# A change to a kernel

A Trainium2 kernel in raw Bass. Each change is traced through the code before it is run; then its result is given, and at the end why.

## The inputs

From the reference program:

~~~python
kernel_name = 'mk_flamingo_gated_d4_seqx_r8_b5ca84'
~~~

The reference program's inputs, by name, type and shape:

~~~text
x: float32 [4, 256, 256]
ctx_1024: float32 [4, 256, 128]
fside_BxSx2_0: float32 [4, 256, 2]
g_xattn: float32 [4]
g_ffn: float32 [4]
L0_xattn_in_proj_w: float32 [256, 128]
L0_xattn_conv_w: float32 [256, 1, 4]
L0_xattn_conv_b: float32 [256]
L0_xattn_x_proj_w: float32 [40, 256]
L0_xattn_dt_proj_w: float32 [256, 8]
L0_xattn_dt_proj_b: float32 [256]
L0_xattn_A_log: float32 [256, 16]
L0_xattn_D: float32 [256]
L0_ffn_gate_weight: float32 [16, 256]
L0_ffn_expert_bias: float32 [16]
L0_ffn_gate_proj: float32 [16, 128, 256]
L0_ffn_up_proj: float32 [16, 128, 256]
L0_ffn_down_proj: float32 [16, 256, 128]
L0_ffn_shared_gate: float32 [128, 256]
L0_ffn_shared_up: float32 [128, 256]
L0_ffn_shared_down: float32 [256, 128]
L1_xattn_in_proj_w: float32 [256, 128]
L1_xattn_conv_w: float32 [256, 4]
L1_xattn_conv_b: float32 [256]
L1_xattn_x_proj_w: float32 [40, 256]
L1_xattn_dt_proj_w: float32 [256, 8]
L1_xattn_dt_proj_b: float32 [256]
L1_xattn_A_log: float32 [256, 16]
L1_xattn_D: float32 [256]
L1_ffn_w_gate_up: float32 [2048, 256]
L1_ffn_w_proj: float32 [256, 1024]
L2_xattn_Wq: float32 [256, 256]
L2_xattn_Wkv: float32 [128, 512]
L2_xattn_Wout: float32 [256, 256]
L2_xattn_bout: float32 [256]
L2_ffn_gate_w: float32 [256, 768]
L2_ffn_up_w: float32 [256, 768]
L2_ffn_down_w: float32 [768, 256]
L2_ffn_gate_scale: float32 [768]
L2_ffn_up_scale: float32 [768]
L2_ffn_down_scale: float32 [256]
L3_xattn_Wq: float32 [128, 128]
L3_xattn_bq: float32 [128]
L3_xattn_Wk: float32 [128, 128]
L3_xattn_bk: float32 [128]
L3_ffn_gate_w: float32 [16, 256]
L3_ffn_w1: float32 [16, 176, 256]
L3_ffn_w2: float32 [16, 256, 176]
L3_ffn_w3: float32 [16, 176, 256]
L3_ffn_sw1: float32 [352, 256]
L3_ffn_sw2: float32 [256, 352]
L3_ffn_sw3: float32 [352, 256]
~~~

## The kernel

This version passes the check below. Parts that the changes do not touch are left out, as marked.

~~~python
from contextlib import ExitStack
import numpy as np
import concourse.bass as bass
from concourse import mybir
ALU = mybir.AluOpType
ACT = mybir.ActivationFunctionType
F32 = mybir.dt.float32
BF16 = mybir.dt.bfloat16
I32 = mybir.dt.int32
AX = mybir.AxisListType
P = 128
BATCH = 4
SEQ = 256
TOK = BATCH * SEQ
NT = TOK // P
DIM = 256
DC = DIM // P
CTX = 128
HALF = TOK // 2
# ... lines 20 to 24 left out
NEXP = 16
HEADS = 32
HD = 8
# ... lines 28 to 31 left out
TWO_PI = 2 * np.pi
# ... lines 33 to 39 left out
for _f in FFN:
    _f["cols"] = _f["units"] * _f["width"]
# ... lines 42 to 49 stand in the diff
for _c, _w in COLS:
    COL_AT[_c] = (_n, _w)
# ... lines 52 to 59 left out
def flamingo(nc, a, out, stop_after):
    with ExitStack() as ctx:
# ... lines 62 to 65 left out
        X = sb("X", [P, NT, DIM])
        Z = sb("Z", [P, NT, DIM])
        ZT = sb("ZT", [P, DC, TOK])
        ctxT = sb("ctxT", [P, TOK])
        cols = sb("cols", [P, NCOLS])
        ident = sb("ident", [P, P])
# ... lines 72 to 76 left out
        WGU = 12672
        W = sb("W", [P, WGU + 6400])
        M = sb("M", [P, 19656])
        N = sb("N", [P, 4096])
        ps = ctx.enter_context(nc.psum_tensor("ps", [P, 8, 512], F32))
        dbl_dram = [nc.dram_tensor(f"dbl_scratch{l}", (2 * NSTATE, TOK), F32, kind="Internal").ap() for l in (0, 1)]
        def col(name):
            at, w = COL_AT[name]
            return cols[:, at:at + w]
        class Region:
            def __init__(self, tensor):
                self.tensor, self.at = tensor, 0
            def take(self, n):
                self.at += n
                assert self.at <= self.tensor.shape[1], self.at
                return self.tensor[:, self.at - n:self.at]
# ... lines 93 to 133 left out
        gscale = m.take(96)
        gscale_b = m.take(48).bitcast(BF16)
# ... lines 136 to 158 stand in the diff
        f8s = m.take(1536 + DIM)
        m = Region(M)
        q3 = m.take(TOK)
        k3 = m.take(TOK)
        e3 = m.take(BATCH * 2 * SEQ).rearrange("p (b q k) -> p b q k", b=BATCH, q=2)
        att3T = m.take(BATCH * 2 * SEQ).rearrange("p (b k q) -> p b k q", b=BATCH, k=2)
# ... lines 165 to 167 left out
        def S(name):
            if name not in sems:
                sems[name] = sem(name)
            return sems[name]
        names = ["ld_x", "ld_ctx", "ld_cols", "ld_mw", "ld_w0", "tanh_done", "dve_chain", "pool_chain", "act_chain",
                 "ln_mv", "ln_rstd", "z_done", "zt_tr", "zt_done",
                 "inproj", "xpad_done", "conv_done", "u_done", "xdbl_ps", "xdbl_done", "dbl_out", "dtps", "sp_in", "sp_abs",
                 "sp_exp", "sp_ln", "delta_done", "du_done", "a_done", "dA_rdy", "dBu_rdy", "h_rdy", "hC_rdy", "y_acc",
                 "taps", "acur", "silu2_done", "dA1_rdy", "dBu1_rdy", "h1_rdy", "hC1_rdy", "y1_acc", "sz_done", "yg_done", "y_tr", "xm_done", "out_done", "bc0", "bc1", "fin",
# ... lines 177 to 183 stand in the diff
            S(n)
        block = ctx.enter_context(nc.Block())
        def ln_vector(dve, link, k):
            for t in range(NT):
                nc.vector.bn_stats(stats[:, t, :], X[:, t, :]).then_inc(S("dve_chain"), 1)
# ... lines 189 to 193 left out
            for t in range(NT):
                nc.vector.tensor_scalar(Z[:, t, :], X[:, t, :], mv[:, t, 0:1], rstd[:, t:t + 1],
                                        ALU.subtract, ALU.mult).then_inc(S("z_done"), 1)
        def ln_gpsimd(pool, link, k):
            pool.wait_ge(S("ln_mv"), NT * (k + 1))
            link(nc.gpsimd.tensor_scalar(vpe[:], mv[:, :, 1], LN_EPS, None, ALU.add))
            nc.gpsimd.tensor_tensor(rstd[:], vpe[:], col("mhalf"), ALU.pow).then_inc(S("ln_rstd"), 1)
# ... lines 201 to 210 left out
        def ln_scalar(act, k, kt):
            for half in range(2):
                for c in range(DC):
                    act.wait_ge(S("zt_tr"), 4 * kt + 2 * half + c + 1)
                    nc.scalar.activation(ZT[:, c, half * HALF:(half + 1) * HALF], ps[:, 4 + 2 * half + c, :],
                                         ACT.Copy).then_inc(S("zt_done"), 1)
# ... lines 217 to 219 left out
        def load_rows(sp, l, n, par):
            for dst, row in ((Bb, n[0]), (Cb, n[1])) if isinstance(n, tuple) else ((Bb, n), (Cb, n + NSTATE)):
                src = dbl_dram[l][row, :] if isinstance(row, int) else dbl_dram[l][bass.ds(row, 1), :]
                src = src.rearrange("(o n) -> o n", o=1) if isinstance(row, int) else src
                sp.dma_start(dst[:, par, :], src.to_broadcast([P, TOK])).then_inc(S(f"bc{par}"), 16)
# ... lines 225 to 421 left out
            def steps(i, first):
                for par in range(2):
                    pool.wait_ge(S(f"bc{par}"), 32 + i * 32)
                    for t in range(2):
                        if not (first and par == 0):
                            pool.wait_ge(S("h_rdy"), i * 4 + 2 * par + t - 1)
                        nc.gpsimd.tensor_tensor(dBu[:, t, :], du[0][:, t, :], Bb[:, par, :],
                                                ALU.mult).then_inc(S("dBu_rdy"), 1)
# ... lines 430 to 434 left out
            def steps(i, first):
                for par in range(2):
                    for t in range(2):
                        g = i * 4 + 2 * par + t
                        dve.wait_ge(S("dA_rdy"), g + 1)
                        dve.wait_ge(S("dBu_rdy"), g + 1)
                        if not (first and par == 0):
                            dve.wait_ge(S("hC_rdy"), g - 1)
                        nc.vector.tensor_tensor_scan(hst[:, t, :], dA[:, t, :], dBu[:, t, :], 0.0,
                                                     ALU.mult, ALU.add).then_inc(S("h_rdy"), 1)
                    dve.wait_ge(S(f"bc{par}"), 32 + i * 32)
                    for t in range(2):
                        g = i * 4 + 2 * par + t
                        dve.wait_ge(S("h_rdy"), g + 1)
                        if not (first and par == 0):
                            dve.wait_ge(S("y_acc"), g - 1)
                        nc.vector.tensor_tensor(hC[:, t, :], hst[:, t, :], Cb[:, par, :],
                                                ALU.mult).then_inc(S("hC_rdy"), 1)
# ... lines 453 to 566 left out
                nc.gpsimd.tensor_tensor(inv[:, par:par + 1], sumsq[:, par:par + 1], col("rms_eps"), ALU.add).then_inc(S("pool_chain"), 1)
                pool.wait_ge(S("pool_chain"), at + 1)
                nc.gpsimd.tensor_tensor(inv[:, par:par + 1], inv[:, par:par + 1], col("mhalf")[:, 0:1],
                                        ALU.pow).then_inc(S("pool_chain"), 1)
# ... lines 571 to 600 left out
            def body(i, par, first):
                t = i * 2 + par
                pe.wait_ge(S("ztt_rdy"), zbase + (t + 1) * per_tile)
                for s in range(nu):
                    if not (first and s < 2):
                        pe.wait_ge(S("h_done"), UNIT_BASE[f] + t * nu + s - 1)
                    for c in range(DC):
                        last = nc.tensor.matmul(ps[:, UBANK[(par * nu + s) % 2], 0:2 * w],
                                                ztt[:, par, c, :], gu[:, c, s, :], start=(c == 0), stop=(c == DC - 1))
                    last.then_inc(S("up_done"), 1)
                    if s < 3 and not first:
                        turn_down(t - 1, 1 - par, nu + s)
                    turn_down(t, par, s)
            def tail(t):
                for s in range(3):
                    turn_down(t, 1, nu + s)
# ... lines 617 to 621 left out
            def evacuate(t, par, s):
                if f == 1 and s == nu + 1:
                    act.wait_ge(S("h_done"), UNIT_BASE[f] + (t + 1) * nu)
                    if not (isinstance(t, int) and t < 2):
                        act.wait_ge(S("inv_done"), t - 1)
                    nc.scalar.activation(square, hidden(f, par)[:, 0:spec["cols"]], ACT.Square, scale=spec["cols"] ** -0.5,
                                         accum_out=sumsq[:, par:par + 1]).then_inc(S("sq_done"), 1)
                for c in slots[s][1]:
                    k = min(P, spec["cols"] - c * P)
                    act.wait_ge(S("tr_done"), CHUNK_BASE[f] + t * nch + c + 1)
                    nc.scalar.activation(hT[0:k, c % 4, :], ps[0:k, TBANK[(par * nch + c) % 2], 0:P],
                                         ACT.Copy).then_inc(S("hT_done"), 1)
            def body(i, par, first):
                t = i * 2 + par
                if f == 0:
                    mamba1_columns(act, t)
                for s in range(nu):
                    act.wait_ge(S("up_done"), UNIT_BASE[f] + t * nu + s + 1)
                    func, scale = (ACT.Tanh, 0.5) if f == 0 else (ACT.Silu, 1.0)
                    nc.scalar.activation(sg[:, (par * nu + s) % 2, 0:w], ps[:, UBANK[(par * nu + s) % 2], 0:w],
                                         func, scale=scale).then_inc(S("silu_done"), 1)
                    if s < 3 and not first:
                        evacuate(t - 1, 1 - par, nu + s)
                    evacuate(t, par, s)
                    if f == 0 and s < 16 and s % 4 < 2:
                        mamba1_scalar(act, t, s)
            def tail(t):
                for s in range(3):
                    evacuate(t, 1, nu + s)
# ... lines 651 to 663 left out
            def body(i, par, first):
                t = i * 2 + par
                for s in range(nu):
                    dve.wait_ge(S("silu_done"), UNIT_BASE[f] + t * nu + s + 1)
                    slot = (par * nu + s) % 2
                    hv = hidden(f, par)[:, s * w:(s + 1) * w]
                    if f == 0:
                        nc.vector.scalar_tensor_tensor(sg[:, slot, 0:w], sg[:, slot, 0:w], 1.0, ps[:, UBANK[slot], 0:w],
                                                       ALU.add, ALU.mult).then_inc(S("silu2_done"), 1)
                        dve.wait_ge(S("silu2_done"), t * nu + s + 1)
                    if f in (0, 3):
                        nc.vector.scalar_tensor_tensor(hv, sg[:, slot, 0:w], cwt[:, par, s:s + 1],
                                                       ps[:, UBANK[slot], w:2 * w], ALU.mult,
                                                       ALU.mult).then_inc(S("h_done"), 1)
                    else:
                        nc.vector.tensor_tensor(hv, sg[:, slot, 0:w], ps[:, UBANK[slot], w:2 * w],
                                                ALU.mult).then_inc(S("h_done"), 1)
                    if s == 2 and not first:
                        update(t - 1, 1 - par)
                    if f == 0 and s:
                        mamba1_vector(dve, t, s - 1)
# ... lines 685 to 723 left out
        def router_vector(dve, link, r):
# ... lines 725 to 759 left out
            else:
# ... lines 761 to 764 left out
                mx = sm[:, 0:NT].rearrange("p (t o) -> p t o", o=1).to_broadcast([P, NT, NEXP])
# ... lines 766 to 769 left out
                rc = sm[:, 2 * NT:3 * NT].rearrange("p (t o) -> p t o", o=1).to_broadcast([P, NT, NEXP])
# ... lines 771 to 773 left out
        def ternary_vector(dve, link):
# ... lines 775 to 787 left out
            nc.vector.tensor_tensor(tq2, wb, tq1, ALU.add).then_inc(S("wq_done"), 1)
        psb = ps[:].rearrange("p b n -> p (b n)").bitcast(BF16).rearrange("p (b n) -> p b n", b=8)
        def ternary_tensor(pe):
            pe.wait_ge(S("wq_done"), 1)
            for bank in range(6):
                for k in range(8):
                    if bank < 4:
                        at = ((bank % 2) * 8 + k) * DIM + (bank // 2) * P
                    else:
                        at = 4096 + (bank - 4) * 1024 + k * P
                    last = nc.tensor.transpose(psb[:, bank, k * P:(k + 1) * P], tq2[:, at:at + P], identb)
                last.then_inc(S("wq_tr"), 1)
        def ternary_scalar(act):
            _, gu, dn = ffn_views(1)
            for bank in range(6):
                act.wait_ge(S("wq_tr"), bank + 1)
                dst = gu[:, bank // 2, :, (bank % 2) * P:(bank % 2 + 1) * P] if bank < 4 else \
                    dn[:, 0:8, (bank - 4) * P:(bank - 3) * P]
                nc.scalar.activation(dst, psb[:, bank, :].rearrange("p (k n) -> p k n", k=8), ACT.Copy).then_inc(S("w1_rdy"), 1)
        def fp8_vector(dve, link):
            dve.wait_ge(S("ld_f2"), 64)
            for at, n, sat, in ((0, 3072, 0), (WGU, 1536, 1536)):
# ... lines 810 to 813 left out
                link(nc.vector.tensor_tensor(w, w, c, ALU.add))
                link(nc.vector.tensor_tensor(w, w, c, ALU.subtract))
                if at == 0:
                    w4 = w.rearrange("p (c n) -> p c n", c=DC)
                    sc_ = f8s[:, 0:1536].rearrange("p (o n) -> p o n", o=1).to_broadcast([P, DC, 1536])
                else:
# ... lines 820 to 825 stand in the diff
            lo = TWO_PI - hi
            magic = 1.5 * 2.0 ** 23
# ... lines 828 to 834 stand in the diff
                link(nc.vector.scalar_tensor_tensor(dst, turns, -lo, dst, ALU.mult, ALU.add))
# ... lines 836 to 854 stand in the diff
                nc.scalar.activation(dst, dst, ACT.Sin).then_inc(S("trig"), 1)
            act.wait_ge(S("ld_a2"), 128)
            for g in range(4):
# ... lines 858 to 863 stand in the diff
                for t in range(2):
# ... lines 865 to 868 left out
            for c in range(2):
                for x, w in enumerate((wk2, wks2)):
                    for half in range(2):
                        last = nc.tensor.matmul(ps[:, 4 * c + 2 * x + half, :], w[:, c * P:(c + 1) * P],
                                                ctxT[:, half * HALF:(half + 1) * HALF], start=True, stop=True)
# ... lines 874 to 880 stand in the diff
                            last = nc.tensor.matmul(ps[:, 4 * c + 2 * x + half, :], w[:, z, c * P:(c + 1) * P],
# ... lines 882 to 997 stand in the diff
            att2 = att.rearrange("p t h n -> p t (h n)")
# ... lines 999 to 1004 left out
            for g in range(4):
                pe.wait_ge(S("att_T"), 2 * (g // 2) + 2)
                for t in range(2):
                    for c in range(DC):
                        last = nc.tensor.matmul(ps[:, 4 + g, t * DIM:(t + 1) * DIM],
                                                ZT[:, c, (2 * g + t) * P:(2 * g + t + 1) * P], wo2[:, c, :],
# ... lines 1011 to 1017 stand in the diff
                    nc.scalar.activation(ZT[:, c, half * HALF:(half + 1) * HALF], ps[:, 2 * half + c, :],
                                         ACT.Copy).then_inc(S("att_T"), 1)
        def attn2_out_vector(dve, link):
# ... lines 1021 to 1027 stand in the diff
                nc.vector.scalar_tensor_tensor(xv, tmp, tanh_g[:, 2:3], xv, ALU.mult, ALU.add).then_inc(S("a2_done"), 1)
                dve.wait_ge(S("a2_done"), g + 1)
        def attn3_tensor(pe):
            pe.wait_ge(S("ld_a3"), 32)
            for x, w in enumerate((wq3, wk3)):
# ... lines 1033 to 1061 left out
        def attn3_scalar(act):
            for x, (dst, bias) in enumerate(((q3, "bq3"), (k3, "bk3"))):
                act.wait_ge(S("qk3"), x + 1)
                nc.scalar.activation(dst, ps[:, 2 * x:2 * x + 2, :].rearrange("p a n -> p (a n)"), ACT.Identity,
                                     bias=col(bias)).then_inc(S("qk3_rdy"), 1)
            for b in range(BATCH):
                act.wait_ge(S("mx3"), b + 1)
                for q in range(2):
                    nc.scalar.activation(e3[:, b, q, :], ps[:, 4 + b, q * SEQ:(q + 1) * SEQ], ACT.Exp,
                                         bias=nm3[:, 2 * b + q:2 * b + q + 1],
# ... lines 1072 to 1075 left out
        def attn3_vector(dve, link):
            for b in range(BATCH):
                dve.wait_ge(S("s3"), b + 1)
                nc.vector.tensor_reduce(nm3[:, 2 * b:2 * b + 2], ps[:, 4 + b, :].rearrange("p (q k) -> p q k", q=2), AX.X,
                                        ALU.max, negate=True).then_inc(S("mx3"), 1)
            for b in range(BATCH):
                dve.wait_ge(S("e3_done"), 2 * b + 2)
                link(nc.vector.reciprocal(rcp3[:, 2 * b:2 * b + 2], sum3[:, 2 * b:2 * b + 2]))
                rc = rcp3[:, 2 * b:2 * b + 2].rearrange("p (q o) -> p q o", o=1).to_broadcast([P, 2, SEQ])
                nc.vector.tensor_tensor(e3[:, b], e3[:, b], rc, ALU.mult).then_inc(S("n3"), 1)
        def attn3_out_vector(dve):
            for b in range(BATCH):
                dve.wait_ge(S("y3"), b + 1)
                xv = X[:, 2 * b:2 * b + 2, :].rearrange("p a n -> p (a n)")
                nc.vector.scalar_tensor_tensor(xv, ps[:, 4 + b, :], tanh_g[:, 3:4], xv, ALU.mult,
                                               ALU.add).then_inc(S("a3_done"), 1)
            dve.wait_ge(S("a3_done"), 4)
        class Link:
            def __init__(self, eng, s):
                self.eng, self.s, self.count = eng, s, 0
            def __call__(self, ins):
                self.count += 1
                ins.then_inc(self.s, 1)
                self.eng.wait_ge(self.s, self.count)
        @block.sync
        def _(sp):
# ... lines 1102 to 1108 left out
            sp.dma_start(ident[:], a["ident"]).then_inc(S("ld_cols"), 16)
            sp.dma_start(X[:], a["x"]).then_inc(S("ld_x"), 16)
# ... lines 1111 to 1117 left out
            _, gu, dn = ffn_views(0)
            sp.dma_start(gu, a["gu0"]).then_inc(S("ld_w0"), 16)
            sp.dma_start(dn, a["dn0"]).then_inc(S("ld_w0"), 16)
            mamba1_sync(sp)
# ... lines 1122 to 1135 stand in the diff
            sp.dma_start(wq3, a["wq3"]).then_inc(S("ld_a3"), 16)
            sp.dma_start(wk3, a["wk3"]).then_inc(S("ld_a3"), 16)
            _, gu, dn = ffn_views(3)
            sp.dma_start(gu, a["gu3"]).then_inc(S("ld_w3"), 16)
            sp.dma_start(dn, a["dn3"]).then_inc(S("ld_w3"), 16)
            sp.wait_ge(S("x_done"), 4 * NT)
            sp.dma_start(out, X[:]).then_inc(S("out_done"), 16)
            sp.wait_ge(S("out_done"), 16)
        @block.scalar
        def _(act):
            act.wait_ge(S("ld_cols"), 32)
            nc.scalar.activation(tanh_g[:], col("tg"), ACT.Tanh).then_inc(S("tanh_done"), 1)
# ... lines 1148 to 1150 left out
            act.wait_ge(S("y_tr"), BATCH)
# ... lines 1152 to 1173 left out
        def _(pool):
# ... lines 1175 to 1192 left out
        def _(pe):
# ... lines 1194 to 1205 left out
            pe.wait_ge(S("xm_done"), 2 * BATCH)
            ternary_tensor(pe)
            pe.wait_ge(S("w1_rdy"), 6)
            ln_tensor(pe, 3, 1)
            ffn_tensor(pe, 1)
            pe.wait_ge(S("x_done"), 2 * NT)
# ... lines 1212 to 1215 left out
            pe.wait_ge(S("a2_done"), 4)
# ... lines 1217 to 1219 left out
            pe.wait_ge(S("x_done"), 3 * NT)
# ... lines 1221 to 1227 left out
        def _(dve):
# ... lines 1229 to 1245 left out
            ln_vector(dve, link, 3)
# ... lines 1247 to 1252 stand in the diff
            fp8_vector(dve, link)
# ... lines 1254 to 1261 left out
def lay_out(i):
    def rows(w):
# ... lines 1264 to 1266 left out
    a["x"] = np.ascontiguousarray(i["x"].reshape(NT, P, DIM).transpose(1, 0, 2))
    a["ctxT"] = np.ascontiguousarray(i["ctx_1024"].reshape(TOK, CTX).T)
    a["ident"] = np.eye(P, dtype=f32)
    chan = np.arange(P)
    parts = {
# ... lines 1272 to 1281 stand in the diff
        n = f"L{l}_xattn_"
        two = lambda v: v.reshape(2, P, -1).transpose(1, 0, 2).reshape(P, -1)
        parts[f"conv_w{l}"] = two(i[n + "conv_w"].reshape(DIM, DCONV))
        parts[f"conv_b{l}"] = two(i[n + "conv_b"])
        parts[f"dt_b{l}"] = two(i[n + "dt_proj_b"])
# ... lines 1287 to 1304 left out
    a["dn0"] = rows(d0)
    def naturals(w):
        return np.ascontiguousarray(w.reshape(-1, P, w.shape[1]).transpose(1, 0, 2).reshape(P, -1))
    a["gu1"] = naturals(i["L1_ffn_w_gate_up"])
# ... lines 1309 to 1314 stand in the diff
    a["wk2"], a["wks2"] = np.ascontiguousarray(wk), np.ascontiguousarray(wk[:, swap])
    a["wv2"] = np.ascontiguousarray(i["L2_xattn_Wkv"][:, DIM:])
    a["wo2"] = rows(i["L2_xattn_Wout"])
    a["bout2"] = i["L2_xattn_bout"][None, :]
# ... lines 1319 to 1344 left out
~~~

## The check

Each version is built for the chip and then run in the instruction-level simulator with its race detector on. The run must end, and the outputs must be finite and agree with the reference within bounds. A version can fail by a data race, a semaphore race, a deadlock, NaN or inf, wrong values, a read of memory that it has not written, or a refusal by the build. The simulator fills memory that was never written with NaN and refuses most reads of bytes that still belong to an earlier tile. The race detector takes semaphore waits and drains, with what follows from them, as order. Queue order serves between TensorE's matmuls and transposes, except in the row-tile case below; on another engine it does not order a compute instruction's write after an earlier compute instruction's read, whatever the distance. It also counts as data races, when nothing orders them, two engines on one PSUM bank and 32-partition quadrant, reads included; two matmuls from different row tiles of one tiling mode into one bank and quadrant; and two Pool instructions in which different Q7 cores both read or both write the same 16 partitions, the cores being counted from each operand's start partition. A wait on an engine's compute instruction covers its earlier compute instructions. Most reads of SBUF or PSUM bytes last written under another tensor's name are refused, padding included.

## Change 1, to the kernel above

~~~diff
--- before.py
+++ after.py
@@ -42,8 +42,8 @@
     _f["chunks"] = -(-_f["cols"] // P)
 UNIT_BASE = [sum(NT * f["units"] for f in FFN[:k]) for k in range(5)]
 CHUNK_BASE = [sum(NT * f["chunks"] for f in FFN[:k]) for k in range(5)]
-COLS = [("tg", 8), ("freq", 1), ("sign", 1), ("headmask", 16), ("bq3", 1), ("bk3", 1),
-        ("ebias", 16), ("mhalf", 8), ("rms_eps", 1)]
+COLS = [("tg", 8), ("freq", 1), ("sign", 1), ("bq3", 1), ("bk3", 1),
+        ("ebias", 16), ("mhalf", 8), ("ones", 8), ("rms_eps", 1)]
 for _l in (0, 1):
     COLS += [(f"conv_w{_l}", 2 * DCONV), (f"conv_b{_l}", 2), (f"dt_b{_l}", 2), (f"alog{_l}", 2 * NSTATE), (f"D{_l}", 2)]
 COL_AT, _n = {}, 0
@@ -136,23 +136,31 @@
         gthr = m.take(96)
         identb = m.take(64).bitcast(BF16)
         m = Region(M)
-        posc = N[:, 0:TOK]
-        cosT = m.take(TOK)
-        sinT = m.take(TOK)
-        qrot = m.take(2 * TOK).rearrange("p (c n) -> p c n", c=2)
-        krot = m.take(2 * TOK).rearrange("p (c n) -> p c n", c=2)
+        kst = m.take(HEADS * TOK // 2).bitcast(BF16).rearrange("p (h n) -> p h n", h=HEADS)
         vaug = m.take(NT * HEADS * (HD + 1)).rearrange("p (t h n) -> p t h n", t=NT, h=HEADS)
-        prob = m.take(BATCH * 2 * SEQ).rearrange("p (b q k) -> p b q k", b=BATCH, q=2)
-        probT = m.take(BATCH * 2 * SEQ).rearrange("p (b k q) -> p b k q", b=BATCH, k=2)
-        km = m.take(2 * TOK).rearrange("p (r n) -> p r n", r=2)
+        wo2 = m.take(2 * DIM).rearrange("p (c n) -> p c n", c=2)
+        bout2 = m.take(DIM)
+        m = Region(W)
+        qst = m.take(HEADS * TOK // 2).bitcast(BF16).rearrange("p (h n) -> p h n", h=HEADS)
         att = m.take(NT * DIM).rearrange("p (t h n) -> p t h n", t=NT, h=HEADS)
         negmax = m.take(2 * 8).rearrange("p (r n) -> p r n", r=2)
         orcp = m.take(2 * 8).rearrange("p (r n) -> p r n", r=2)
+        mrest = m.take(8)
+        mparts = m.take(24).bitcast(BF16).rearrange("p (r n) -> p r n", r=2)
+        mrows = m.take(P).bitcast(BF16).rearrange("p (r n) -> p r n", r=2)
+        identb2 = m.take(64).bitcast(BF16)
+        probT = N[:].rearrange("p (r b k q) -> p r b k q", r=2, b=BATCH, k=2)
+        m = Region(M)
+        m.at = HEADS * TOK // 4
+        posc, cosT, sinT, turns, swp, rest = (m.take(TOK) for _ in range(6))
         wq2 = m.take(2 * DIM).rearrange("p (c n) -> p c n", c=2)
         wqs2 = m.take(2 * DIM).rearrange("p (c n) -> p c n", c=2)
         wk2, wks2, wv2 = m.take(DIM), m.take(DIM), m.take(DIM)
-        wo2 = m.take(2 * DIM).rearrange("p (c n) -> p c n", c=2)
-        bout2 = m.take(DIM)
+        assert m.at <= HEADS * TOK // 2
+        rot = W[:, 8192:8192 + 2 * TOK].rearrange("p (r n) -> p r n", r=2)
+        parts = N[:, 0:3 * TOK].bitcast(BF16).rearrange("p (r i n) -> p r i n", r=2, i=3)
+        parts_dram = [nc.dram_tensor(f"parts_scratch{x}", (3, P, TOK), BF16, kind="Internal").ap() for x in range(4)]
+        max_dram = nc.dram_tensor("max_scratch", (HEADS, 3 * NT, P), BF16, kind="Internal").ap()
         m = Region(M)
         m.at = 2 * 3168 + 1024
         f8c = m.take(4608)
@@ -177,7 +185,8 @@
                  "ztt_rdy", "up_done", "silu_done", "h_done", "tr_done", "hT_done", "y_done", "x_done", "sq_done", "inv_done",
                  "logits", "scores", "cw_done", "rt_in",
                  "ld_m1", "ld_t", "wq_done", "wq_tr", "w1_rdy", "ld_a2", "trig_in", "trig", "kproj", "qproj", "vproj", "v_rdy",
-                 "k_rdy", "q_rdy", "km_rdy", "s_done", "mx_done", "e_done", "t_done", "pt_done", "av_done", "rc_done",
+                 "rot_rdy", "part1", "rest", "part2", "parts_rdy", "parts_out0", "parts_out1", "stack0", "stack1", "ones",
+                 "s_done", "mx_done", "m_chain", "mrow_out0", "mrow_out1", "mrow_in0", "mrow_in1", "st_done", "e_done", "av_done", "rc_done",
                  "o_used", "att_tr", "att_T", "oproj", "a2_done", "ld_f2", "w2_rdy", "ld_a3", "qk3", "qk3_rdy", "s3", "mx3",
                  "e3_done", "n3", "t3", "att3_rdy", "y3", "a3_done", "ld_w3"]
         for n in names:
@@ -820,6 +829,8 @@
                     w4 = w.rearrange("p (c n) -> p c n", n=DIM)
                     sc_ = f8s[:, 1536:].rearrange("p (o n) -> p o n", o=1).to_broadcast([P, 6, DIM])
                 nc.vector.tensor_tensor(w4, w4, sc_, ALU.mult).then_inc(S("w2_rdy"), 1)
+        SPLIT = 9 * HD
+        DEEP = SPLIT + 3
         def attn2_vector_prep(dve, link):
             dve.wait_ge(S("ld_a2"), 128)
             hi = float(np.float32(6.28125))
@@ -828,7 +839,6 @@
             lim = 3.1415925
             link(nc.vector.tensor_scalar(posc, posc, col("freq"), None, ALU.mult))
             for k, dst in enumerate((sinT, cosT)):
-                turns = km[:, 0, :]
                 link(nc.vector.tensor_scalar(turns, posc, 1.0 / TWO_PI, 0.25 * k, ALU.mult, ALU.add))
                 link(nc.vector.tensor_scalar(turns, turns, magic, magic, ALU.add, ALU.subtract))
                 link(nc.vector.scalar_tensor_tensor(dst, turns, -hi, posc, ALU.mult, ALU.add))
@@ -836,19 +846,42 @@
                 if k:
                     link(nc.vector.tensor_scalar(dst, dst, np.pi / 2, None, ALU.add))
                 nc.vector.tensor_scalar(dst, dst, lim, -lim, ALU.min, ALU.max).then_inc(S("trig_in"), 1)
+            link(nc.vector.memset(vaug[:, :, :, HD:HD + 1], 1.0))
             dve.wait_ge(S("trig"), 2)
             link(nc.vector.tensor_scalar(sinT, sinT, col("sign"), None, ALU.mult))
-            link(nc.vector.memset(vaug[:, :, :, HD:HD + 1], 1.0))
-            for x, (dst, got, ready) in enumerate(((krot, "kproj", "k_rdy"), (qrot, "qproj", "q_rdy"))):
-                for c in range(2):
-                    dve.wait_ge(S(got), c + 1)
-                    b4 = 4 * c
-                    raw = ps[:, b4:b4 + 2, :].rearrange("p a n -> p (a n)")
-                    swapped = ps[:, b4 + 2:b4 + 4, :].rearrange("p a n -> p (a n)")
-                    link(nc.vector.tensor_tensor(dst[:, c, :], raw, cosT, ALU.mult))
-                    link(nc.vector.tensor_tensor(km[:, 1, :], swapped, sinT, ALU.mult))
-                    nc.vector.tensor_tensor(dst[:, c, :], dst[:, c, :], km[:, 1, :], ALU.add).then_inc(S(ready), 1)
-                    dve.wait_ge(S(ready), c + 1)
+        def rotate(dve, link, x):
+            c, got = x % 2, ("kproj", "qproj")[x // 2]
+            dve.wait_ge(S(got), c + 1)
+            raw = ps[:, 4 * c:4 * c + 2, :].rearrange("p a n -> p (a n)")
+            swapped = ps[:, 4 * c + 2:4 * c + 4, :].rearrange("p a n -> p (a n)")
+            link(nc.vector.tensor_tensor(rot[:, c, :], raw, cosT, ALU.mult))
+            link(nc.vector.tensor_tensor(swp, swapped, sinT, ALU.mult))
+            nc.vector.tensor_tensor(rot[:, c, :], rot[:, c, :], swp, ALU.add).then_inc(S("rot_rdy"), 1)
+        def split_vector(dve, x):
+            c = x % 2
+            dve.wait_ge(S("rot_rdy"), x + 1)
+            dve.wait_ge(S("part1"), x + 1)
+            if x:
+                dve.wait_ge(S("parts_rdy"), x)
+            nc.vector.tensor_tensor(rest, rot[:, c, :], parts[:, c, 0, :], ALU.subtract).then_inc(S("rest"), 1)
+            dve.wait_ge(S("rest"), x + 1)
+            dve.wait_ge(S("part2"), x + 1)
+            nc.vector.tensor_tensor(parts[:, c, 2, :], rest, parts[:, c, 1, :], ALU.subtract).then_inc(S("parts_rdy"), 1)
+        def split_scalar(act, x):
+            c = x % 2
+            act.wait_ge(S("rot_rdy"), x + 1)
+            if x >= 2:
+                act.wait_ge(S(f"parts_out{c}"), 16)
+            nc.scalar.activation(parts[:, c, 0, :], rot[:, c, :], ACT.Copy).then_inc(S("part1"), 1)
+            act.wait_ge(S("rest"), x + 1)
+            nc.scalar.activation(parts[:, c, 1, :], rest, ACT.Copy).then_inc(S("part2"), 1)
+        def attn2_vector_split(dve, link):
+            for x in range(5):
+                if x < 4:
+                    rotate(dve, link, x)
+                if x:
+                    split_vector(dve, x - 1)
+            link(nc.vector.tensor_copy(identb2, ident[:]))
         def attn2_scalar_prep(act):
             for k, dst in enumerate((sinT, cosT)):
                 act.wait_ge(S("trig_in"), k + 1)
@@ -858,6 +891,8 @@
                 act.wait_ge(S("vproj"), g + 1)
                 nc.scalar.activation(vaug[:, 2 * g:2 * g + 2, :, 0:HD],
                                      ps[:, g, :].rearrange("p (t h n) -> p t h n", t=2, h=HEADS), ACT.Copy).then_inc(S("v_rdy"), 1)
+            for x in range(4):
+                split_scalar(act, x)
         def attn2_tensor_prep(pe):
             pe.wait_ge(S("ld_a2"), 128)
             for g in range(4):
@@ -874,7 +909,7 @@
                 last.then_inc(S("kproj"), 1)
             pe.wait_ge(S("zt_done"), 12)
             for c in range(2):
-                pe.wait_ge(S("k_rdy"), c + 1)
+                pe.wait_ge(S("rot_rdy"), c + 1)
                 for x, w in enumerate((wq2, wqs2)):
                     for half in range(2):
                         for z in range(DC):
@@ -882,116 +917,200 @@
                                                     ZT[:, z, half * HALF:(half + 1) * HALF], start=(z == 0),
                                                     stop=(z == DC - 1))
                 last.then_inc(S("qproj"), 1)
-            pe.wait_ge(S("q_rdy"), 2)
-        def heads(eng, body, tail):
-            body(0, 0, 0, True)
-            body(0, 0, 1, False)
-            with eng.Fori(1, 8) as i:
-                body(0, i, 0, False)
-                body(0, i, 1, False)
-            with eng.Fori(0, 8) as i:
-                body(1, i, 0, False)
-                body(1, i, 1, False)
-            tail(HEADS - 1)
+            pe.wait_ge(S("rot_rdy"), 4)
+        def attn2_stacks_sync(sp):
+            for x in range(4):
+                sp.wait_ge(S("parts_rdy"), x + 1)
+                sp.dma_start(parts_dram[x].rearrange("i p n -> p i n"), parts[:, x % 2]).then_inc(S(f"parts_out{x % 2}"), 16)
+            for c in range(2):
+                sp.wait_ge(S(f"parts_out{c}"), 32)
+                for stack, x in ((qst, 2 + c), (kst, c)):
+                    for i in range(3):
+                        for j in range(3):
+                            src = parts_dram[x][i if x >= 2 else j].rearrange("(h d) n -> d h n", d=HD)
+                            at = (3 * i + j) * HD
+                            sp.dma_start(stack[at:at + HD, 16 * c:16 * c + 16, :], src).then_inc(S(f"stack{c}"), 16)
+                if c == 0:
+                    sp.wait_ge(S("parts_rdy"), 4)
+            sp.dma_start(M[SPLIT:DEEP, 0:HEADS * TOK // 2], a["ones"].to_broadcast([3, HEADS * TOK // 2])).then_inc(S("ones"), 16)
+        LAG = 6
+        AHEAD = LAG // 2
+        STEPS = HEADS // 2
+        def steps(eng, body, last_row, middle, tail):
+            for s in range(AHEAD + 2):
+                body(s, True, s >= AHEAD)
+            with eng.Fori(AHEAD + 2, STEPS // 2) as s:
+                body(s, True, True)
+            middle()
+            with eng.Fori(STEPS // 2, STEPS) as s:
+                body(s, True, True)
+            last_row()
+            with eng.Fori(STEPS, STEPS + AHEAD) as s:
+                body(s, False, True)
+            tail()
+        known = lambda s: isinstance(s, int)
+        def turn_count(s, j, k):
+            return k + 1 if known(s) and s == 0 and j == 0 and k < 2 else s * 10 + (5 * j + k)
+        def attn2_maxima_sync(sp):
+            def rows_out(s, j, done):
+                sp.wait_ge(S("mx_done"), done)
+                dst = max_dram[2 * s + j] if known(s) else \
+                    max_dram[bass.ds(s * 2 + j, 1)].rearrange("o r n -> (o r) n")
+                sp.dma_start(dst, mrows[0:3 * NT, j, :]).then_inc(S(f"mrow_out{j}"), 16)
+            def rows_in(s, j, landed):
+                sp.wait_ge(S(f"mrow_out{j}"), landed)
+                h = 2 * s + j if known(s) else s * 2 + j
+                src = max_dram[h] if known(s) else max_dram[bass.ds(h, 1)].rearrange("o r n -> (o r) n")
+                src = src.rearrange("(i t) n -> i (t n)", i=3)
+                dst = qst[SPLIT:DEEP, h, :] if known(s) else qst[SPLIT:DEEP, bass.ds(h, 1), :].rearrange("p o n -> p (o n)")
+                sp.dma_start(dst, src).then_inc(S(f"mrow_in{j}"), 16)
+            rows_out(0, 0, 7)
+            with sp.Fori(0, STEPS - 1) as s:
+                odd, even, landed = sp.snap(s * 10 + 12), sp.snap(s * 10 + 17), sp.snap(s * 16 + 16)
+                rows_in(s, 0, landed)
+                rows_out(s, 1, odd)
+                rows_out(sp.snap(s + 1), 0, even)
+                rows_in(s, 1, landed)
+            rows_in(STEPS - 1, 0, 16 * STEPS)
+            rows_out(STEPS - 1, 1, 5 * HEADS)
+            rows_in(STEPS - 1, 1, 16 * STEPS)
         def attn2_gpsimd(pool):
-            pool.wait_ge(S("k_rdy"), 2)
-            pool.wait_ge(S("q_rdy"), 2)
-            def body(c, i, par, first):
-                h = i * 2 + (16 * c + par)
-                if not (c == 0 and isinstance(i, int)):
-                    pool.wait_ge(S("s_done"), (h - 1) * 4)
-                hh = i * 2 + par
-                mask = col("headmask")[:, hh:hh + 1] if isinstance(hh, int) else col("headmask")[:, bass.ds(hh, 1)]
-                nc.gpsimd.tensor_tensor(km[:, par, :], krot[:, c, :], mask.to_broadcast([P, TOK]), ALU.mult).then_inc(S("km_rdy"), 1)
-            heads(pool, body, lambda h: None)
+            def split_maxima(s, j, first):
+                pool.wait_ge(S("mx_done"), turn_count(s, j, 4))
+                if not first:
+                    pool.wait_ge(S("s_done"), turn_count(s, j, 2) - 5)
+                nm, p = negmax[:, j, :], [mparts[:, j, i * 8:(i + 1) * 8] for i in range(3)]
+                at = s * 8 + 4 * j
+                nc.gpsimd.tensor_tensor(p[0], nm, col("ones"), ALU.mult).then_inc(S("m_chain"), 1)
+                pool.wait_ge(S("m_chain"), at + 1)
+                nc.gpsimd.tensor_tensor(mrest, nm, p[0], ALU.subtract).then_inc(S("m_chain"), 1)
+                pool.wait_ge(S("m_chain"), at + 2)
+                nc.gpsimd.tensor_tensor(p[1], mrest, col("ones"), ALU.mult).then_inc(S("m_chain"), 1)
+                pool.wait_ge(S("m_chain"), at + 3)
+                nc.gpsimd.tensor_tensor(p[2], mrest, p[1], ALU.subtract).then_inc(S("m_chain"), 1)
+            for j in range(2):
+                split_maxima(0, j, True)
+            with pool.Fori(1, STEPS) as s:
+                for j in range(2):
+                    split_maxima(s, j, False)
         def attn2_tensor(pe):
             pe.wait_ge(S("v_rdy"), 4)
-            def turn(h, par, b):
-                pe.wait_ge(S("e_done"), (h * 4 + b) * 2 + 2)
-                if not (b < 2 and isinstance(h, int) and h == 0):
-                    pe.wait_ge(S("pt_done"), h * 4 + b - 1)
+            pe.wait_ge(S("stack0"), 18 * 16)
+            pe.wait_ge(S("ones"), 16)
+            def at_head(stack, rows, s, j, lo, hi):
+                h = s * 2 + j
+                return stack[0:rows, h, lo:hi] if known(s) else \
+                    stack[0:rows, bass.ds(h, 1), lo:hi].rearrange("p o n -> p (o n)")
+            def scores(s, j, b):
+                k = b + b // 2
+                first = known(s) and s == 0 and j == 0
+                if not (first and b < 2):
+                    pe.wait_ge(S("mx_done"), {2: 2, 3: 1}[b] if first else turn_count(s, j, k) - 2)
                 for q in range(2):
+                    last = nc.tensor.matmul(ps[:, (5 * j + k) % 2, q * SEQ:(q + 1) * SEQ],
+                                            at_head(qst, SPLIT, s, j, b * SEQ + q * P, b * SEQ + (q + 1) * P),
+                                            at_head(kst, SPLIT, s, j, b * SEQ, (b + 1) * SEQ), start=True, stop=True)
+                last.then_inc(S("s_done"), 1)
+            def turn_maxima(s, j, mx, bank):
+                pe.wait_ge(S("m_chain"), s * 8 + 4 * j)
+                pe.wait_ge(S("mx_done"), mx)
+                nc.tensor.transpose(psb[0:3 * NT, bank, 0:P], mparts[:, 1 - j, :], identb2).then_inc(S("s_done"), 1)
+            def turned_scores(s, j, r):
+                if r == 0:
+                    pe.wait_ge(S(f"mrow_in{j}"), s * 16 + 16)
+                if not (known(s) and s == 0 and j == 0):
+                    pe.wait_ge(S("e_done"), s * 4 + (2 * j + r - 1))
+                for b in (2 * r, 2 * r + 1):
                     for k in range(2):
-                        last = nc.tensor.transpose(ps[:, 4 + b % 2, (2 * k + q) * P:(2 * k + q + 1) * P],
-                                                   prob[:, b, q, k * P:(k + 1) * P], ident[:])
-                last.then_inc(S("t_done"), 1)
-            def weigh(h, par, b):
-                pe.wait_ge(S("pt_done"), h * 4 + b + 1)
-                if b == 0 and not (isinstance(h, int) and h < 2):
-                    pe.wait_ge(S("o_used"), h - 1)
-                for q in range(2):
-                    o = ps[:, 6 + par, (2 * b + q) * (HD + 1):(2 * b + q + 1) * (HD + 1)]
-                    for k in range(2):
-                        v = vaug[:, 2 * b + k, h, :] if isinstance(h, int) else \
-                            vaug[:, 2 * b + k, bass.ds(h, 1), :].rearrange("p o n -> p (o n)")
-                        last = nc.tensor.matmul(o, probT[:, b, k, q * P:(q + 1) * P], v, start=(k == 0), stop=(k == 1))
-                if b == 3:
+                        last = nc.tensor.matmul(ps[:, 2 + b, k * SEQ:(k + 1) * SEQ],
+                                                at_head(kst, DEEP, s, j, b * SEQ + k * P, b * SEQ + (k + 1) * P),
+                                                at_head(qst, DEEP, s, j, b * SEQ, (b + 1) * SEQ), start=True, stop=True)
+                last.then_inc(S("st_done"), 1)
+            def weigh(s, j, r):
+                pe.wait_ge(S("e_done"), s * 4 + (2 * j + r + 1))
+                if r == 0 and not (known(s) and s == 0):
+                    pe.wait_ge(S("o_used"), s * 2 + (j - 1))
+                h = s * 2 + j
+                for b in (2 * r, 2 * r + 1):
+                    for q in range(2):
+                        o = ps[:, 6 + j, (2 * b + q) * (HD + 1):(2 * b + q + 1) * (HD + 1)]
+                        for k in range(2):
+                            v = vaug[:, 2 * b + k, h, :] if known(s) else \
+                                vaug[:, 2 * b + k, bass.ds(h, 1), :].rearrange("p o n -> p (o n)")
+                            last = nc.tensor.matmul(o, probT[:, j, b, k, q * P:(q + 1) * P], v, start=(k == 0), stop=(k == 1))
+                if r == 1:
                     last.then_inc(S("av_done"), 1)
-            def body(c, i, par, first):
-                h = i * 2 + (16 * c + par)
-                pe.wait_ge(S("km_rdy"), h + 1)
-                for b in range(BATCH):
-                    if not first:
-                        pe.wait_ge(S("e_done"), (h * 4 + b - 3) * 2)
-                    for q in range(2):
-                        last = nc.tensor.matmul(ps[:, b, q * SEQ:(q + 1) * SEQ],
-                                                qrot[:, c, b * SEQ + q * P:b * SEQ + (q + 1) * P],
-                                                km[:, par, b * SEQ:(b + 1) * SEQ], start=True, stop=True)
-                    last.then_inc(S("s_done"), 1)
-                    if not first:
-                        turn(h - 1, 1 - par, b)
-                        if b:
-                            weigh(h - 1, 1 - par, b - 1)
-                if not first:
-                    weigh(h - 1, 1 - par, 3)
-            def tail(h):
-                for b in range(BATCH):
-                    turn(h, 1, b)
-                    if b:
-                        weigh(h, 1, b - 1)
-                weigh(h, 1, 3)
-            heads(pe, body, tail)
+            def body(s, maxima, values):
+                e = s - AHEAD
+                for j in range(2):
+                    before = (e, 0) if j else (e - 1, 1)
+                    for r in range(2):
+                        if maxima:
+                            scores(s, j, 2 * r)
+                            scores(s, j, 2 * r + 1)
+                            if r == 0 and not (known(s) and s == 0 and j == 0):
+                                turn_maxima(s, j, turn_count(s, j, 2) - 2, j)
+                        if values:
+                            turned_scores(e, j, r)
+                            if not (known(e) and e == 0 and j == 0):
+                                weigh(*before, r)
+            def tail():
+                for r in range(2):
+                    weigh(STEPS - 1, 1, r)
+            steps(pe, body, lambda: turn_maxima(STEPS, 0, 5 * HEADS - 1, 0),
+                  lambda: pe.wait_ge(S("stack1"), 18 * 16), tail)
         def attn2_scalar(act):
-            def body(c, i, par, first):
-                h = i * 2 + (16 * c + par)
-                for b in range(BATCH):
-                    act.wait_ge(S("mx_done"), h * 4 + b + 1)
-                    if not first:
-                        act.wait_ge(S("t_done"), h * 4 + b - 3)
-                    for q in range(2):
-                        nc.scalar.activation(prob[:, b, q, :], ps[:, b, q * SEQ:(q + 1) * SEQ], ACT.Exp,
-                                             bias=negmax[:, par, 2 * b + q:2 * b + q + 1]).then_inc(S("e_done"), 1)
-            heads(act, body, lambda h: None)
+            def body(s, maxima, values):
+                if not values:
+                    return
+                e = s - AHEAD
+                for j in range(2):
+                    for r in range(2):
+                        act.wait_ge(S("st_done"), e * 4 + (2 * j + r + 1))
+                        if r == 0 and not (known(e) and e == 0):
+                            act.wait_ge(S("av_done"), e * 2 + (j - 1))
+                        nc.scalar.activation(probT[:, j, 2 * r:2 * r + 2].rearrange("p b k q -> p (b k q)"),
+                                             ps[:, 2 + 2 * r:4 + 2 * r, :].rearrange("p b n -> p (b n)"), ACT.Exp,
+                                             scale=1.0 / np.sqrt(HD)).then_inc(S("e_done"), 1)
+            steps(act, body, lambda: None, lambda: None, lambda: None)
         def attn2_vector(dve):
-            def evacuate(h, par, b):
-                dve.wait_ge(S("t_done"), h * 4 + b + 1)
-                if not (isinstance(h, int) and h == 0) and b == 0:
-                    dve.wait_ge(S("av_done"), h)
-                nc.vector.tensor_copy(probT[:, b].rearrange("p k q -> p (k q)"), ps[:, 4 + b % 2, :]).then_inc(S("pt_done"), 1)
-            def output(h, par):
-                dve.wait_ge(S("av_done"), h + 1)
-                o = ps[:, 6 + par, 0:8 * (HD + 1)].rearrange("p (t n) -> p t n", t=8)
-                nc.vector.reciprocal(orcp[:, par, :], o[:, :, HD]).then_inc(S("rc_done"), 1)
-                dve.wait_ge(S("rc_done"), h + 1)
-                dst = att[:, :, h, :] if isinstance(h, int) else att[:, :, bass.ds(h, 1), :].rearrange("p t o n -> p t (o n)")
-                rc = orcp[:, par, :].rearrange("p (t o) -> p t o", o=1).to_broadcast([P, 8, HD])
+            def maximum(s, j, b):
+                k = b + b // 2
+                if b == 0 and not (known(s) and s == 0):
+                    dve.wait_ge(S("m_chain"), s * 8 + (4 * j - 4))
+                dve.wait_ge(S("s_done"), turn_count(s, j, k))
+                nc.vector.tensor_reduce(negmax[:, j, 2 * b:2 * b + 2],
+                                        ps[:, (5 * j + k) % 2, :].rearrange("p (q k) -> p q k", q=2), AX.X, ALU.max,
+                                        negate=True).then_inc(S("mx_done"), 1)
+            def row_out(s, j, turned):
+                dve.wait_ge(S("s_done"), turned)
+                if not (known(s) and s * 2 + j < 3):
+                    dve.wait_ge(S(f"mrow_out{1 - j}"), s * 16 + (0 if j else -16))
+                nc.vector.tensor_copy(mrows[0:3 * NT, 1 - j, :], psb[0:3 * NT, j, 0:P]).then_inc(S("mx_done"), 1)
+            def output(s, j):
+                dve.wait_ge(S("av_done"), s * 2 + (j + 1))
+                h = s * 2 + j
+                o = ps[:, 6 + j, 0:NT * (HD + 1)].rearrange("p (t n) -> p t n", t=NT)
+                nc.vector.reciprocal(orcp[:, j, :], o[:, :, HD]).then_inc(S("rc_done"), 1)
+                dve.wait_ge(S("rc_done"), s * 2 + (j + 1))
+                dst = att[:, :, h, :] if known(s) else att[:, :, bass.ds(h, 1), :].rearrange("p t o n -> p t (o n)")
+                rc = orcp[:, j, :].rearrange("p (t o) -> p t o", o=1).to_broadcast([P, NT, HD])
                 nc.vector.tensor_tensor(dst, o[:, :, 0:HD], rc, ALU.mult).then_inc(S("o_used"), 1)
-            def body(c, i, par, first):
-                h = i * 2 + (16 * c + par)
-                for b in range(BATCH):
-                    dve.wait_ge(S("s_done"), h * 4 + b + 1)
-                    nc.vector.tensor_reduce(negmax[:, par, 2 * b:2 * b + 2],
-                                            ps[:, b, :].rearrange("p (q k) -> p q k", q=2), AX.X, ALU.max,
-                                            negate=True).then_inc(S("mx_done"), 1)
-                    if not first:
-                        evacuate(h - 1, 1 - par, b)
-                if not first:
-                    output(h - 1, 1 - par)
-            def tail(h):
-                for b in range(BATCH):
-                    evacuate(h, 1, b)
-                output(h, 1)
-            heads(dve, body, tail)
+            def body(s, maxima, values):
+                e = s - AHEAD
+                for j in range(2):
+                    for b in range(BATCH):
+                        if maxima:
+                            maximum(s, j, b)
+                        if b == 1:
+                            if maxima and not (known(s) and s == 0 and j == 0):
+                                row_out(s, j, turn_count(s, j, 2))
+                            if values and not (known(e) and e == 0):
+                                output(e - 1, j)
+            def tail():
+                for j in range(2):
+                    output(STEPS - 1, j)
+            steps(dve, body, lambda: row_out(STEPS, 0, 5 * HEADS), lambda: None, tail)
             dve.wait_ge(S("o_used"), HEADS)
         def attn2_out_tensor(pe):
             pe.wait_ge(S("o_used"), HEADS)
@@ -1011,7 +1130,6 @@
                                                 start=(c == 0), stop=(c == DC - 1))
                 last.then_inc(S("oproj"), 1)
         def attn2_out_scalar(act):
-            act.wait_ge(S("q_rdy"), 2)
             for half in range(2):
                 for c in range(DC):
                     act.wait_ge(S("att_tr"), 2 * half + c + 1)
@@ -1021,7 +1139,7 @@
             for g in range(4):
                 dve.wait_ge(S("oproj"), g + 1)
                 bo = bout2.rearrange("p (o n) -> p o n", o=1).to_broadcast([P, 2, DIM])
-                tmp = prob[:, 0].rearrange("p q k -> p (q k)")
+                tmp = N[:, 0:512]
                 link(nc.vector.tensor_tensor(tmp.rearrange("p (t n) -> p t n", t=2),
                                              ps[:, 4 + g, :].rearrange("p (t n) -> p t n", t=2), bo, ALU.add))
                 xv = X[:, 2 * g:2 * g + 2, :].rearrange("p a n -> p (a n)")
@@ -1122,14 +1240,16 @@
             sp.wait_ge(S("xm_done"), 2 * BATCH)
             sp.dma_start(nat[:, 0:4096], a["gu1"]).then_inc(S("ld_t"), 16)
             sp.dma_start(nat[:, 4096:6144], a["dn1"]).then_inc(S("ld_t"), 16)
-            sp.wait_ge(S("x_done"), 2 * NT)
+            sp.wait_ge(S("w1_rdy"), 6)
             for dst, n in ((posc, "pos"), (wq2, "wq2"), (wqs2, "wqs2"), (wk2, "wk2"), (wks2, "wks2"), (wv2, "wv2"),
                            (wo2, "wo2"), (bout2, "bout2")):
                 sp.dma_start(dst, a[n] if n != "bout2" else a[n].to_broadcast([P, DIM])).then_inc(S("ld_a2"), 16)
+            attn2_stacks_sync(sp)
+            attn2_maxima_sync(sp)
             _, gu, dn = ffn_views(2)
+            sp.wait_ge(S("st_done"), 2 * 28)
             sp.dma_start(gu, a["gu2"]).then_inc(S("ld_f2"), 16)
             sp.dma_start(dn, a["dn2"]).then_inc(S("ld_f2"), 16)
-            sp.wait_ge(S("a2_done"), 4)
             sp.dma_start(f8s[:, 0:1536], a["gus2"].to_broadcast([P, 1536])).then_inc(S("ld_f2"), 16)
             sp.dma_start(f8s[:, 1536:], a["dns2"].to_broadcast([P, DIM])).then_inc(S("ld_f2"), 16)
             sp.wait_ge(S("x_done"), 3 * NT)
@@ -1247,6 +1367,7 @@
             ffn_vector(dve, 1)
             ln_vector(dve, link, 4)
             attn2_vector_prep(dve, link)
+            attn2_vector_split(dve, link)
             attn2_vector(dve)
             attn2_out_vector(dve, link)
             ln_vector(dve, link, 5)
@@ -1272,10 +1393,9 @@
         "tg": np.broadcast_to(np.concatenate([i["g_xattn"], i["g_ffn"]]), (P, 8)),
         "freq": (10000.0 ** (-((chan % 4) // 2) / 2.0)).astype(f32)[:, None],
         "sign": np.where(chan % 2 == 0, -1.0, 1.0).astype(f32)[:, None],
-        "headmask": (chan[:, None] // HD == np.arange(16)[None, :]).astype(f32) * f32(1 / np.sqrt(HD)),
         "bq3": i["L3_xattn_bq"][:, None], "bk3": i["L3_xattn_bk"][:, None],
         "ebias": np.broadcast_to(i["L0_ffn_expert_bias"], (P, NEXP)),
-        "mhalf": np.full((P, 8), -0.5, f32),
+        "mhalf": np.full((P, 8), -0.5, f32), "ones": np.ones((P, 8), f32),
         "rms_eps": np.full((P, 1), RMS_EPS, f32),
     }
     for l in (0, 1):
@@ -1309,6 +1429,7 @@
     a["dn1"] = naturals(i["L1_ffn_w_proj"])
     swap = np.arange(DIM) ^ 1
     a["pos"] = np.ascontiguousarray(i["fside_BxSx2_0"].reshape(TOK, 2).T[(chan % HD) // 4])
+    a["ones"] = np.full((1, HEADS * TOK // 2), 0x3F803F80, np.uint32).view(f32)
     a["wq2"] = rows(i["L2_xattn_Wq"])
     a["wqs2"] = rows(np.ascontiguousarray(i["L2_xattn_Wq"][:, swap]))
     wk = i["L2_xattn_Wkv"][:, :DIM]
~~~

### Trace

**Step 1. Hunks in order.**
- COLS drops `headmask` and adds `ones`.
- M, W and N are re-planned: `kst`, `vaug`, `wo2`, `bout2` in M; `qst`, `att`, small tiles in W; `probT` and `parts` in N; DRAM scratches `parts_dram` (four tensors) and `max_dram`.
- Semaphore names change.
- Prep moves to rotate/split over `rot_rdy`, `part1`, `rest`, `part2`, `parts_rdy`.
- `attn2_stacks_sync`, `attn2_maxima_sync` and the head pipeline on all engines are new (banks 0-1 scores, 2-5 turned scores, 6-7 outputs).
- `attn2_out_scalar` loses a wait; `tmp` moves to N.
- SP loads move: `w1_rdy` 6 for `ld_a2`, `st_done` 56 for `ld_f2`.
- Host arrays: `ones` added.

**Step 2. Space.** M: 16384+2304+512+256 = 19456 of 19656 words. W: 16384+2048+16+16+8+24+128+64 = 18688 of 19072. N: 2·4·2·256 = 4096 exactly. The temporaries run from M 8192 to 16128, under the asserted 16384. All fit.

**Step 3. Do the stacks overwrite live temporaries?** Heads 0-15 of `kst` are M[0:8192] and of `qst` W[0:8192]. The temporaries and `rot` (W 8192-10240) begin at 8192. The c=1 stack comes after `parts_rdy` 4. That last subtract follows `part2` 4, so ACT has read `rest`; it also follows every rotate, so PE has read the weights. `parts[:, 1]` in N must leave before `probT` is written: PE waits `ones` 16, issued after SP waited `parts_out1` 32. Closed there.

**Step 4. Rotate/split trips.** x=2 rewrites `rot[:,0]`; split 0 already waited `part1` 1 and `rest` 1, so both readers are done. `swp` is rewritten after a link, which covers the previous add. ACT waits `parts_out0` 16 before x=2's part 0, and DVE's part 2 follows `part1`. The `parts_out0` increments are themselves ordered: the x=2 DMA needs `parts_rdy` 3, which needs that ACT wait. This is sound. ACT must run `ln_scalar` before the prep for `zt_done` 12; that order stands in omitted lines.

**Step 5. Arithmetic.** Rows (3i+j)·8 hold q part i against k part j, giving all nine products over 72 rows. Rows 72-74 hold the three parts of -max against bf16 ones (0x3F80 twice). Exp uses scale 1/√8 on (qk − max), and `vaug`'s ones column gives the sum. The values are right.

**Step 6. Score banks and counts.** With k = 0,1,(turn 2),3,4, banks (5j+k)%2 are 0,1,0,1,0 then 1,0,1,0,1. Head 0 has no turn: counts 1,2,3,4; then (0,1) gives 5,6,7,8,9 = 10s+5j+k. Waiting for count−2 names the previous user of the bank; for head 0, {2:2, 3:1} is right also. The total is 4+31·5+1 = 160 = `5 * HEADS`. No bank clash appears.

**Step 7. Maxima buffers.** Pool's `mparts[:, j]` waits `s_done` at turn_count(s,j,2)−5; for (1,0) this is 7, the turn of head 0. `negmax` waits `m_chain` 8s+4j−4, meaning head h−2 has been split. `mrest` is rewritten after a wait on at+1, which covers the former reads. `mrows[0]` at (s,1) waits `mrow_out0` ≥ 16s; `mrows[1]` at (s,0) waits `mrow_out1` ≥ 16(s−1). These hold.

**Step 8. Does `mrow_out` keep one DMA in flight per semaphore?** SP's loop is rows_in(s,0), rows_out(s,1), rows_out(s+1,0), rows_in(s,1). rows_out(s+1,0) comes after rows_in(s,0)'s `sp.wait_ge(S(f"mrow_out{j}"), landed)`, and rows_out(s+1,1) after rows_in(s,1)'s. At most one increment per semaphore is pending. Order is proved.

**Step 9. Does `mrow_in` have the same property?** rows_in ends `sp.dma_start(dst, src).then_inc(S(f"mrow_in{j}"), 16)`. The only waiter is PE: `pe.wait_ge(S(f"mrow_in{j}"), s * 16 + 16)` in turned_scores, with s = e. SP never waits on `mrow_in`.
First trip, j=0: rows_in(0,0) is issued after `mrow_out0` 16. rows_in(1,0) is issued after `mrow_out0` 32, whose rows_out(1,0) waits `mx_done` 17, the copied turn inside step 1. rows_in(2,0) likewise follows `mx_done` 27, in step 2. PE reaches turned_scores(0,0) only in step 3, with threshold 16.
Can anything force rows_in(0,0) to complete before rows_in(1,0) is issued? `mx_done` 17 comes from DVE, from PE's scores and turns of steps 0-1, and from Pool; none of these waits for `mrow_in`, since the first wait is at step 3. So up to three DMAs raise `mrow_in0` with no order proved among their increments, and the wait for 16 can be met by the second or third, or by a mixture.
All are on SP's queue, but the Trainium skill's DMA page says completion is not FIFO per issuing engine and that two DMAs in flight sharing a semaphore can let a wait pass early; it asks for one semaphore per in-flight slot. A middle trip is alike: at e=5 (step 8) PE waits 96 while rows_in(6,0) and rows_in(7,0) may be pending. `mrow_in1` behaves the same.

**Step 10. Remaining hand-offs.** turned_scores waits `e_done` 2h+r−1, the previous head's exp of those banks. ACT waits `av_done` h−1 before reusing `probT[:, j]`. weigh waits `o_used` h−1 for bank 6+j. Tail: weigh (15,1), then outputs 30 and 31. No cycle is found.

**Step 11. Late and early loads.** `st_done` 56 means heads 0-27; gu2 covers W[0:3072] (heads 0-5), dn2 W[12672:14208] (heads 24-27), `f8s` M[11968:13760] (heads 23-26). All have been read. The `ld_a2` load after `w1_rdy` 6 runs beside FFN 1; FFN scratch placement is in omitted lines, so this is not settled.

**Step 12. Weighing.** Banks, counts, space and values trace clean. The one open fault is `mrow_in0/1`: waits at 16(e+1) with several unordered 16-increments outstanding, present on every schedule from the first turned score. The forecast is a semaphore race.

Verdict before the run: it fails with a semaphore race (chance of passing: 23 in 100).

### Result

The version failed with a semaphore race.

~~~text
SemaphoreRace: PE (I-4216) waits for semaphore $191 mrow_in0 >= 16, which can be met by SP (I-259) (incremented it to 16) and also by SP (I-259) (incremented it to 48): on hardware the wait may pass after either.
~~~

## Trying a fix

Step 9 found this fault. PE's I-4216 is the wait on `mrow_in0` for 16 in `turned_scores`; SP's looped DMA I-259 in `rows_in` raises it to 16 and 48 with no wait between trips. Each DMA must land before its semaphore's next one is issued; `mrow_in1` needs the same.

~~~diff
--- before.py
+++ after.py
@@ -971,5 +971,7 @@
                 rows_out(s, 1, odd)
                 rows_out(sp.snap(s + 1), 0, even)
+                sp.wait_ge(S("mrow_in0"), landed)
                 rows_in(s, 1, landed)
+                sp.wait_ge(S("mrow_in1"), landed)
             rows_in(STEPS - 1, 0, 16 * STEPS)
             rows_out(STEPS - 1, 1, 5 * HEADS)
~~~

Trip s raises each `mrow_in` to 16(s+1), which is `landed`, and SP now waits for it before the next trip. After the loop both stand at 240, so the last two DMAs are ordered too. Later increments follow the ones PE counts. The waits depend only on DMAs already issued, so they add no cycle and no register. The remaining risk is a second fault that the first one hid, in the head pipeline or the left-out lines. Chance of passing: 83 in 100.

The patched version passed the check.

The run confirms the waits against this check; the patched version was not run on a chip. It cures the fault. It gives up overlap: the two `rows_in` DMAs of neighbouring heads can no longer be in flight together inside the loop, though they use different semaphores. "with no wait between trips" is wrong: `rows_in` waits on `mrow_out{j}`; what it lacks is a wait on `mrow_in{j}`.

## Why change 1 failed

The Trainium skill's DMA page gives the rule: completion is not FIFO per issuing engine, and each in-flight slot needs its own semaphore. One semaphore serves several trips when each increment that a wait does not count is ordered after that wait or after the increments that it counted. Before the change no DMA fed the head loop; Pool built `km` and PE waited on `km_rdy`.

This was not run on a chip. The same page says HWDGE adds 16 − k at once. The three-row pattern suggests k = 3, so each transfer adds 13 at once.

The trace in hindsight. Step 9 decided it.

Step 4 (`zt_done` 12 on ACT) and step 11 (FFN 1 scratch beside the early `ld_a2` load) rested on left-out lines. The patch touches neither, and the passing run shows no checker fault there; on a chip both are not run.

To carry over. When a change lets a DMA producer run several trips ahead of its consumer on one counting semaphore, check that every increment that a wait does not count is ordered after that wait or after the increments that it counts, or give each transfer in flight its own semaphore; issuing the transfers on one queue does not order their completions.
